# A change to a kernel

A Trainium2 kernel in Tile for eight cores. Each change is traced through the code before it is run; then its result is given, and at the end why.

## The inputs

From the reference program:

~~~python
kernel_name = 'mk_seq_postln_d1_jaxref_r2_eff1e5'
_drawn_inputs = setup_float32
def setup_float32(seed: int=0):
    np.random.seed(seed)
    _w = jnp.asarray
    def _L0_attn_setup():
        import jax, jax.numpy as jnp
        import numpy as np
        import math
        NUM_RFS = 512
        DIM = 512
        OUT_DIM = 512
        B, S = (4, 1024)
        def _rfs(xw, ab, AB, gs):
            dot_products = jnp.einsum('...d,rd->...r', xw, ab[:, None] * gs)
            correction = (0.5 * jnp.sum(xw * xw, axis=-1))[..., None] * (ab * ab)
            return 1.0 / math.sqrt(NUM_RFS) * AB * jnp.exp(dot_products - correction)
        key = jax.random.key(0)
        k1, k2, k3, k4 = jax.random.split(key, 4)
        x = jax.random.normal(k1, (B, S, DIM), dtype=jnp.float32) * 0.03
        input_weights = jax.random.normal(k2, (OUT_DIM, DIM), dtype=jnp.float32) * 0.03
        xis = jax.random.uniform(k3, (NUM_RFS,), dtype=jnp.float32) * 0.5
        proj_matrix = jax.random.normal(k4, (NUM_RFS, DIM), dtype=jnp.float32)
        return {'x': x, 'input_weights': input_weights, 'xis': xis, 'proj_matrix': proj_matrix}
    _L0_attn_in = _L0_attn_setup()
    def _L0_ffn_setup():
        import jax, jax.numpy as jnp
        import numpy as np
        INPUT_SIZE = 512
        OUTPUT_SIZE = 512
        key = jax.random.key(0)
        kx, kt, kp, ktn, kpn = jax.random.split(key, 5)
        x = jax.random.normal(kx, (8, 1024, INPUT_SIZE), dtype=jnp.float32)
        theta = jax.random.normal(kt, (INPUT_SIZE, OUTPUT_SIZE), dtype=jnp.float32) * 0.02
        phi = jax.random.normal(kp, (INPUT_SIZE, OUTPUT_SIZE), dtype=jnp.float32) * 0.02
        theta_noise = jax.random.normal(ktn, (INPUT_SIZE, OUTPUT_SIZE), dtype=jnp.float32) * 0.01
        phi_noise = jax.random.normal(kpn, (INPUT_SIZE, OUTPUT_SIZE), dtype=jnp.float32) * 0.01
        return {'x': x, 'theta': theta, 'phi': phi, 'theta_noise': theta_noise, 'phi_noise': phi_noise}
    _L0_ffn_in = _L0_ffn_setup()
    _d = {'L0_attn_x': _L0_attn_in['x'], 'L0_attn_input_weights': _L0_attn_in['input_weights'], 'L0_attn_xis': _L0_attn_in['xis'], 'L0_attn_proj_matrix': _L0_attn_in['proj_matrix'], 'L0_ffn_theta': _L0_ffn_in['theta'], 'L0_ffn_phi': _L0_ffn_in['phi'], 'L0_ffn_theta_noise': _L0_ffn_in['theta_noise'], 'L0_ffn_phi_noise': _L0_ffn_in['phi_noise']}
    _x0 = _d['L0_attn_x']
    _d['L0_attn_x'] = jax.random.normal(jax.random.fold_in(jax.random.key(0), 1), (4, 2048, 512), dtype=_x0.dtype)
    del _x0
    return _d
def setup_float32(seed=0):
    import zlib
    import numpy as np
    out = dict(_drawn_inputs(seed))
    spreads = {}
    factors = {'L0_ffn_theta': 8.0, 'L0_ffn_theta_noise': 8.0}
    for name, (base, spread) in spreads.items():
        noise = np.random.default_rng([zlib.crc32(name.encode()), seed]).standard_normal(out[name].shape)
        drawn = base * np.exp(spread * noise) if base else spread * noise
        out[name] = jnp.asarray(drawn.astype(out[name].dtype))
    for name, factor in factors.items():
        out[name] = (out[name] * factor).astype(out[name].dtype)
    return out
def setup_inputs():
    return {k: jnp.asarray(v).astype(jnp.bfloat16) for k, v in setup_float32(0).items()}
~~~

## The kernel

This version passes the check below.

~~~python
import math
from concourse import bass, mybir
from concourse.libnrt import PhysicalAddress, get_dma_mask_from_physical, logical_to_physical_core_id
ALL = ("core_a", "core_b", "hbm")
ACT = mybir.ActivationFunctionType
ALU = mybir.AluOpType
BF16 = mybir.dt.bfloat16
F32 = mybir.dt.float32
NARMS = 128
FULL, LEFT, RIGHT = slice(0, 512), slice(0, 256), slice(256, 512)
PIECES = [(j, FULL, ((1,), (4, 5), (2, 3), (6, 7))) for j in range(6)]
PIECES += [(j, cl, ((1,), (2, 3, 4, 5, 6, 7))) for j in (6, 7) for cl in (LEFT, RIGHT)]
CHUNKS = []
NSEMS = 0
for _j, _cl, _gr in PIECES:
    CHUNKS.append((_j, _cl, NSEMS, _gr))
    NSEMS += len(_gr)
def input_shard_spec():
    return {
        "L0_attn_x": (("core_a", "core_b"), "hbm", None),
        "L0_attn_input_weights": (ALL, None),
        "L0_ffn_theta": (None, ALL),
        "L0_ffn_phi": (None, ALL),
        "L0_ffn_theta_noise": (None, ALL),
        "L0_ffn_phi_noise": (None, ALL),
    }
def kernel(tc, ins, outs):
    nc = tc.nc
    x = ins["L0_attn_x"]
    w = ins["L0_attn_input_weights"]
    xis = ins["L0_attn_xis"]
    g = ins["L0_attn_proj_matrix"]
    out = outs[0]
    out_v = out[:, :, :].rearrange("b (h p j) d -> p (b h) j d", h=2, p=128, j=8)
    groups = [list(range(8))]
    PI = math.pi
    NJ = 8
    EPS = 1e-5
    with (
        tc.sbuf_pool(name="const", bufs=1) as cp,
        tc.sbuf_pool(name="work", bufs=3) as wp,
        tc.psum_pool(name="ps", bufs=2) as pp,
    ):
        xs = cp.tile([128, NJ, 512], BF16, name="xs")
        xv = x[0, :, :].rearrange("(p j) d -> p j d", j=NJ)
        gs = cp.tile([128, 4, 512], BF16, name="gs")
        gv = g[:, :].rearrange("(t p) d -> p t d", p=128)
        ws = cp.tile([64, 512], BF16, name="ws")
        tp = cp.tile([128, 2, 2, 4, 64], BF16, name="tp")
        abc = cp.tile([128, 4], BF16, name="abc")
        abr = cp.tile([128, 512], BF16, name="abr")
        tpn = ["theta", "theta_noise", "phi", "phi_noise"]
        def load_tp(eng, i):
            eng.dma_start(out=tp[:, i // 2, i % 2], in_=ins["L0_ffn_" + tpn[i]][:, :].rearrange("(k p) o -> p k o", p=128))
        nc.sync.dma_start(out=xs[:, 0:2], in_=xv[:, 0:2])
        nc.scalar.dma_start(out=gs[:, 0:2], in_=gv[:, 0:2])
        nc.sync.dma_start(out=xs[:, 2:4], in_=xv[:, 2:4])
        nc.scalar.dma_start(out=gs[:, 2:4], in_=gv[:, 2:4])
        nc.sync.dma_start(out=ws[:], in_=w[:, :])
        nc.sync.dma_start(out=abr[:], in_=xis[None, :].to_broadcast([128, 512]))
        nc.sync.dma_start(out=abc[:], in_=xis[:].rearrange("(t p) -> p t", p=128))
        for i in range(4):
            load_tp(nc.sync, i)
        nc.sync.dma_start(out=xs[:, 4:8], in_=xv[:, 4:8])
        warm = cp.tile([128, 128], BF16, name="warm")
        ident = cp.tile([128, 128], BF16, name="ident")
        mean1 = cp.tile([128, 128], F32, name="mean1")
        nega = cp.tile([128, 512], BF16, name="nega")
        ab = cp.tile([128, 4], F32, name="ab")
        nac = cp.tile([128, 4], F32, name="nac")
        xb = cp.tile([128, 512], F32, name="xb")
        z = cp.tile([128, 4, 512], F32, name="z")
        bia = cp.tile([128, 4], F32, name="bia")
        gT = cp.tile([128, 4, 512], BF16, name="gT")
        wT = cp.tile([128, 4, 64], BF16, name="wT")
        xT = cp.tile([128, 4, 1024], BF16, name="xT")
        x4 = cp.tile([128, 4, 1024], BF16, name="x4")
        x2 = cp.tile([128, 2, 1024], BF16, name="x2")
        xsq = cp.tile([128, 1024], BF16, name="xsq")
        w4 = cp.tile([128, 4, 64], BF16, name="w4")
        w2 = cp.tile([128, 2, 64], BF16, name="w2")
        wsq = cp.tile([128, 64], BF16, name="wsq")
        ang = cp.tile([128, 2, 256], F32, name="ang")
        rnd = cp.tile([128, 2, 256], F32, name="rnd")
        trig = cp.tile([128, 2, 4, 64], F32, name="trig")
        cs_mine = cp.tile([128, 2, 4, 64], BF16, name="cs_mine")
        w_mine = cp.tile([128, 4, 64], BF16, name="w_mine")
        w_all = cp.tile([128, 4, 8, 64], BF16, name="w_all")
        cs_all = cp.tile([128, 8, 8, 64], BF16, name="cs_all")
        recv = cp.tile([128, 7, NJ, 512], BF16, name="recv")
        fT = cp.tile([128, 4, 1024], BF16, name="fT")
        yT = cp.tile([128, 4, 1024], BF16, name="yT")
        res = cp.tile([128, NJ, 512], BF16, name="res")
        blk = lambda b: slice(b * 512, (b + 1) * 512)
        c128 = lambda k: slice(k * 128, (k + 1) * 128)
        MAGIC = 12582912.0
        tsum = cp.tile([128, 2, 2, 64], F32, name="tsum")
        junk = cp.tile([128, 1], F32, name="junk")
        tpv = tp[:].rearrange("p a b k o -> p a b (k o)")
        def transpose_x(j, tag):
            pt = pp.tile([128, 4, 128], BF16, name="pt", tag=tag)
            for k in range(4):
                nc.tensor.transpose(pt[:, k], xs[:, j, c128(k)], ident[:])
            nc.vector.tensor_copy(xT[:, :, c128(j)], pt[:])
        def transpose_g(t, tag):
            pt = pp.tile([128, 4, 128], BF16, name="ptg", tag=tag)
            for k in range(4):
                nc.tensor.transpose(pt[:, k], gs[:, t, c128(k)], ident[:])
            nc.scalar.copy(gT[:, :, c128(t)], pt[:])
        def square_x(eng, sl):
            eng.tensor_tensor(x4[:, :, sl], xT[:, :, sl], xT[:, :, sl], ALU.mult)
        def sumsq_x(b):
            sl = blk(b)
            nc.vector.tensor_tensor(x2[:, :, sl], x4[:, 0:2, sl], x4[:, 2:4, sl], ALU.add)
            nc.vector.tensor_tensor(xsq[:, sl], x2[:, 0, sl], x2[:, 1, sl], ALU.add)
        def feat_main(ps, b, t, last=False):
            for k in range(4):
                nc.tensor.matmul(ps, gT[:, k, c128(t)], xT[:, k, blk(b)], start=(k == 0), stop=last and k == 3)
        def feat_corr(ps, b, t):
            nc.tensor.matmul(ps, nega[:, c128(t)], xsq[:, blk(b)], start=False, stop=True)
        def feat_exp(ps, b, t):
            nc.scalar.activation(fT[:, t, blk(b)], ps, ACT.Exp, bias=bia[:, t : t + 1], scale=ab[:, t : t + 1])
        def stage2(q, h):
            ps = pp.tile([128, 2, 256], F32, name="ps2", tag="mm")
            sl = slice(q * 256, (q + 1) * 256)
            for i in range(2):
                o = 2 * h + i
                for t in range(4):
                    nc.tensor.matmul(
                        ps[:, i], w_all[:, t, 2 * o : 2 * o + 2, :].rearrange("p a f -> p (a f)"), fT[:, t, sl],
                        start=(t == 0), stop=(t == 3),
                    )
            return ps
        def stage2_add(ps, q, h):
            sl = slice(q * 256, (q + 1) * 256)
            nc.vector.tensor_tensor(yT[:, 2 * h : 2 * h + 2, sl], ps[:], xT[:, 2 * h : 2 * h + 2, sl], ALU.add)
        class Tile3:
            def __init__(self, j, cuts):
                self.j, self.cuts, self.halves = j, cuts, len(cuts) - 1
                self.ri = []
                self.sq = None
            def alloc(self):
                self.sq = wp.tile([128, 2, 512], BF16, name="sq")
                self.s = wp.tile([128, 512], BF16, name="s")
                self.h = wp.tile([128, 512], BF16, name="h")
                self.u = wp.tile([128, 512], BF16, name="u")
                self.yj = wp.tile([128, 512], BF16, name="yj")
                self.acc = wp.tile([128, 4], F32, name="acc")
                self.st = wp.tile([128, 2, 6], F32, name="st")
                self.mv = wp.tile([128, 2], F32, name="mv")
                self.sm = wp.tile([128, 4], F32, name="sm")
                self.rr = wp.tile([128, 1], F32, name="rr")
            def cl(self, hf):
                return slice(self.cuts[hf], self.cuts[hf + 1])
            def mm(self, hf):
                self.ri.append(pp.tile([128, 2, 512], F32, name="ri", tag="ri"))
                cl = self.cl(hf)
                for k in range(4):
                    lhs = yT[:, k, c128(self.j)]
                    for i in range(2):
                        rhs = cs_all[:, 4 * i + k].rearrange("p r o -> p (r o)")[:, cl]
                        nc.tensor.matmul(self.ri[hf][:, i, cl], lhs, rhs, start=(k == 0), stop=(k == 3))
            def ypm(self):
                self.yp = pp.tile([128, 512], BF16, name="yp", tag="yp" if self.j < 6 else "mm")
                for k in range(4):
                    nc.tensor.transpose(self.yp[:, c128(k)], yT[:, k, c128(self.j)], ident[:])
            def square(self, hf):
                cl = self.cl(hf)
                nc.scalar.activation(self.sq[:, :, cl], self.ri[hf][:, :, cl], ACT.Square)
            def add(self, hf):
                cl = self.cl(hf)
                nc.vector.tensor_tensor(self.s[:, cl], self.sq[:, 0, cl], self.sq[:, 1, cl], ALU.add)
            def sqrt(self, hf):
                cl = self.cl(hf)
                nc.scalar.activation(self.h[:, cl], self.s[:, cl], ACT.Sqrt, accum_out=self.acc[:, hf : hf + 1])
            def ysq(self):
                nc.scalar.activation(self.yj[:], self.yp[:], ACT.Square, scale=512.0**-0.5, accum_out=self.acc[:, 2:3])
            def resid(self, hf):
                cl = self.cl(hf)
                nc.vector.tensor_tensor(self.u[:, cl], self.h[:, cl], self.yp[:, cl], ALU.add)
            def bn(self, hf):
                nc.vector.bn_stats(self.st[:, hf], self.u[:, self.cl(hf)])
            def aggr(self):
                if self.halves == 2:
                    nc.vector.tensor_tensor(self.acc[:, 0:1], self.acc[:, 0:1], self.acc[:, 1:2], ALU.add)
                nc.vector.bn_aggr(self.mv[:], self.st[:, 0 : self.halves].rearrange("p a f -> p (a f)"))
            def sa(self):
                acc, sm, mv = self.acc, self.sm, self.mv
                nc.vector.tensor_scalar(sm[:, 0:1], acc[:, 0:1], -1.0 / 512, mv[:, 0:1], ALU.mult, ALU.add)
                nc.vector.tensor_scalar(sm[:, 1:2], mv[:, 1:2], EPS * EPS, None, ALU.add)
            def sb(self):
                acc, sm = self.acc, self.sm
                nc.vector.tensor_scalar(sm[:, 2:3], sm[:, 0:1], sm[:, 0:1], acc[:, 2:3], ALU.mult, ALU.subtract)
            def sd(self):
                nc.scalar.activation(self.sm[:, 3:4], self.sm[:, 2:3], ACT.Sqrt, bias=self.sm[:, 1:2], scale=-EPS)
            def recip(self):
                nc.vector.reciprocal(self.rr[:], self.sm[:, 3:4])
            def norm(self):
                nc.vector.tensor_scalar(
                    res[:, self.j], self.u[:], self.mv[:, 0:1], self.rr[:], ALU.subtract, ALU.mult
                )
        with (
            tc.manual_schedule(engines={mybir.EngineType.PE, mybir.EngineType.DVE, mybir.EngineType.Activation, mybir.EngineType.Pool}),
            tc.collective(
                replica_groups=groups, shared_outs=[w_all[:], cs_all[:], recv[:]], sems=2 + NSEMS
            ) as cc,
        ):
            nc.vector.memset(warm[:], 1.0)
            nc.gpsimd.affine_select(
                out=ident[:], in_=warm[:], pattern=[[-1, 128]], compare_op=ALU.is_equal, fill=0.0, base=0,
                channel_multiplier=1,
            )
            nc.vector.memset(mean1[:], 1.0 / 512)
            nc.scalar.activation(junk[:], warm[:, 0:1], ACT.Exp)
            pwm = pp.tile([128, 512], F32, name="pwm", tag="mm")
            for i in range(22):
                nc.tensor.matmul(pwm[:, :128], warm[:], warm[:], start=True, stop=True)
            transpose_x(0, "yp")
            transpose_x(1, "mm")
            square_x(nc.vector, slice(0, 256))
            transpose_g(0, "yp")
            transpose_g(1, "mm")
            transpose_x(2, "yp")
            transpose_x(3, "mm")
            ptw = pp.tile([128, 4, 64], BF16, name="ptw", tag="yp")
            for k in range(4):
                nc.tensor.transpose(ptw[:, k], ws[:, c128(k)], ident[:64, :64])
            nc.vector.tensor_scalar(nega[:], abr[:], -0.5, None, ALU.mult)
            nc.vector.tensor_copy(wT[:], ptw[:])
            nc.vector.tensor_copy(ab[:], abc[:])
            nc.vector.tensor_tensor(w4[:], wT[:], wT[:], ALU.mult)
            nc.vector.tensor_scalar(bia[:], ab[:], -0.5 * math.log(512.0), None, ALU.add)
            nc.vector.tensor_scalar(nac[:], ab[:], -0.5, None, ALU.mult)
            nc.vector.tensor_tensor(w2[:], w4[:, 0:2], w4[:, 2:4], ALU.add)
            square_x(nc.vector, slice(256, 512))
            nc.vector.tensor_tensor(wsq[:], w2[:, 0], w2[:, 1], ALU.add)
            sumsq_x(0)
            transpose_g(2, "mm")
            transpose_g(3, "yp")
            p0 = []
            def main0(t):
                if t % 2 == 0:
                    p0.append(pp.tile([128, 2, 512], F32, name="pr", tag="ri"))
                feat_main(p0[-1][:, t % 2], 0, t)
            main0(0)
            main0(1)
            eng = nc.gpsimd
            for i in range(2):
                eng.tensor_tensor(ang[:, i], tpv[:, i, 0], tpv[:, i, 1], ALU.add)
                eng.tensor_scalar(ang[:, i], ang[:, i], 1.0 / (2 * PI), 0.25 * (1 - i), ALU.mult, ALU.add)
            pw = pp.tile([128, 4, 64], F32, name="pw", tag="mm")
            for tt in range(4):
                for k in range(4):
                    nc.tensor.matmul(pw[:, tt], gT[:, k, c128(tt)], wT[:, k], start=(k == 0), stop=False)
                nc.tensor.matmul(pw[:, tt], nega[:, c128(tt)], wsq[:], start=False, stop=True)
            for tt in range(4):
                nc.scalar.activation(
                    w_mine[:, tt], pw[:, tt], ACT.Exp, bias=bia[:, tt : tt + 1], scale=ab[:, tt : tt + 1]
                )
            iw = cc.remote_dma_broadcast_einops(
                w_all[:], w_mine[:], remote_sem=cc.sems[0], repeat="R p t f -> S p t R f"
            )
            nc.vector.tensor_scalar(rnd[:], ang[:], MAGIC, MAGIC, ALU.add, ALU.subtract)
            nc.vector.tensor_tensor(ang[:], ang[:], rnd[:], ALU.subtract)
            nc.scalar.activation(
                trig[:].rearrange("p a k o -> p (a k o)"), ang[:].rearrange("p a f -> p (a f)"), ACT.Sin, scale=6.283185
            )
            nc.scalar.activation(junk[:], warm[:, 0:1], ACT.Exp)
            for i in range(2):
                nc.gpsimd.tensor_tensor(tsum[:, i], trig[:, :, 2 * i], trig[:, :, 2 * i + 1], ALU.add)
            nc.gpsimd.tensor_tensor(tsum[:, 0], tsum[:, 0], tsum[:, 1], ALU.add)
            main0(2)
            main0(3)
            for j in range(4, 8):
                transpose_x(j, "yp" if j % 2 else "mm")
            for t in range(4):
                feat_corr(p0[t // 2][:, t % 2], 0, t)
            for t in range(4):
                feat_exp(p0[t // 2][:, t % 2], 0, t)
            square_x(nc.gpsimd, slice(512, 640))
            square_x(nc.vector, slice(640, 1024))
            p1 = [pp.tile([128, 512], F32, name="ps1", tag="yp")[:] for _ in range(2)]
            feat_main(p1[0], 1, 0, True)
            pm = pp.tile([128, 2, 64], F32, name="pm", tag="mm")
            nc.tensor.matmul(pm[:], mean1[:], tsum[:, 0], start=True, stop=True)
            nc.vector.tensor_tensor(
                cs_mine[:], trig[:], pm[:].unsqueeze(2).to_broadcast([128, 2, 4, 64]), ALU.subtract
            )
            ic = cc.remote_dma_broadcast_einops(
                cs_all[:], cs_mine[:].rearrange("p a k o -> p (a k) o"), remote_sem=cc.sems[1],
                repeat="R p t f -> S p t R f",
            )
            cc.wait_inc(cc.sems[0], iw, acquire=[w_all[:]])
            cc.wait_inc(cc.sems[1], ic, acquire=[cs_all[:]])
            sumsq_x(1)
            feat_main(p1[1], 1, 1, True)
            pr1 = pp.tile([128, 2, 512], F32, name="pr", tag="ri")
            p1 += [pr1[:, 0], pr1[:, 1]]
            feat_main(p1[2], 1, 2, True)
            pq = pp.tile([128, 2, 512], F32, name="pq", tag="ri")
            nc.tensor.matmul(pq[:, 0], warm[:], xsq[:, blk(1)], start=True, stop=True)
            nc.scalar.copy(xb[:], pq[:, 0])
            feat_main(p1[3], 1, 3, True)
            def correct1(t):
                nc.vector.scalar_tensor_tensor(z[:, t], xb[:], nac[:, t : t + 1], p1[t], ALU.mult, ALU.add)
            T = [Tile3(j, (0, 512) if j < NJ - 1 else (0, 320, 512)) for j in range(NJ)]
            order = """
                cz0 s2_0_0 ex0 cz1 s2_0_1 a2_0_0 ex1 cz2 s2_1_0 a2_0_1 ex2 cz3 s2_1_1 a2_1_0 ex3 mm0 a2_1_1 tl
                yp0 sq0 mm1 ysq0 add0 sqrt0 yp1 sq1 u0 s2_2_0 bn0 ysq1 add1 mm2 aggr0 a2_2_0 sqrt1 sa0 u1 sb0
                bn1 sd0 yp2 sq2 s2_2_1 rc0 aggr1 nm0 sa1 ysq2 sb1 mm3 add2 sd1 a2_2_1 sqrt2 rc1 nm1 u2 bn2 yp3
                sq3 s2_3_0 aggr2 sa2 ysq3 sb2 add3 mm4 a2_3_0 sd2 sqrt3 rc2 nm2 u3 bn3 yp4 sq4 s2_3_1 aggr3 sa3
                sb3 ysq4 add4 mm5 a2_3_1 sd3 sqrt4 rc3 nm3 u4 bn4 yp5 sq5 yp6 aggr4 yp7 sa4 mm6 sb4 ysq5 add5
                sd4 sqrt5 rc4 nm4 ysq6 u5 mm7a ysq7 bn5 sq6 aggr5 sa5 sb5 sq7a add6 mm7b sd5 add7a sqrt6 rc5 nm5
                sq7b u6 sqrt7a add7b bn6 sqrt7b u7a aggr6 u7b sa6 bn7b sb6 bn7a sd6 rc6 aggr7 nm6 sa7 sb7 sd7
                rc7 nm7
            """
            half = {"mm": Tile3.mm, "sq": Tile3.square, "add": Tile3.add, "sqrt": Tile3.sqrt, "u": Tile3.resid, "bn": Tile3.bn}
            whole = {
                "yp": Tile3.ypm, "ysq": Tile3.ysq, "aggr": Tile3.aggr, "sa": Tile3.sa, "sb": Tile3.sb, "sd": Tile3.sd,
                "rc": Tile3.recip, "nm": Tile3.norm,
            }
            ps2 = {}
            for op in order.split():
                if op.startswith("cz"):
                    correct1(int(op[2:]))
                elif op.startswith("ex"):
                    feat_exp(z[:, int(op[2:])], 1, int(op[2:]))
                elif op == "tl":
                    nc.scalar.activation(junk[:], warm[:, 0:1], ACT.Sqrt)
                elif op.startswith("s2_"):
                    q, h = map(int, op[3:].split("_"))
                    ps2[q, h] = stage2(q, h)
                elif op.startswith("a2_"):
                    q, h = map(int, op[3:].split("_"))
                    stage2_add(ps2[q, h], q, h)
                else:
                    name = op.rstrip("ab") if op[-1] in "ab" else op
                    name = name.rstrip("0123456789")
                    rest = op[len(name):]
                    if name in half:
                        if T[int(rest[0])].sq is None:
                            T[int(rest[0])].alloc()
                        half[name](T[int(rest[0])], 1 if rest[1:] == "b" else 0)
                    else:
                        if T[int(rest)].sq is None:
                            T[int(rest)].alloc()
                        whole[name](T[int(rest)])
            for arm in tc.SwitchCoreId([mybir.EngineType.Pool, mybir.EngineType.SP], n=NARMS):
                rank = arm.logical % 8
                base = arm.logical - rank
                phys = lambda r: logical_to_physical_core_id(base + r, arm.node_id_4 & 1, trn_type="TRN2")
                pa0 = PhysicalAddress.from_phys(phys(0))
                if rank == 0:
                    cc.wait_entry_barrier(synchronizes=[recv[:]])
                    for c, (j, cl, q, gr) in enumerate(CHUNKS):
                        for q, rs in enumerate(gr, q):
                            total = sum(bin(get_dma_mask_from_physical(phys(r), phys(0))).count("1") for r in rs)
                            cc.wait_inc(
                                cc.sems[2 + q], total, acquire=[recv[:, rs[0] - 1 : rs[-1], j, cl]]
                            )
                    for j, cl, _, gr in CHUNKS:
                        if cl.stop == 512:
                            nc.sync.dma_start(out=out_v[:, 0, j], in_=res[:, j])
                        for rs in gr:
                            nc.sync.dma_start(
                                out=out_v[:, rs[0] : rs[-1] + 1, j, cl], in_=recv[:, rs[0] - 1 : rs[-1], j, cl]
                            )
                else:
                    mask = get_dma_mask_from_physical(arm.pa.phys, phys(0))
                    for j, cl, q, gr in CHUNKS:
                        q += [rank in rs for rs in gr].index(True)
                        cc.remote_dma(
                            recv[:, rank - 1, j, cl], res[:, j, cl], remote_sem=cc.sems[2 + q],
                            pid=pa0.pnc, routing_id=pa0.rid, dma_engine_mask=mask,
                        )
~~~

## The check

Each version is built for the chip and then run in the instruction-level simulator with its race detector on. The run must end, and the outputs must be finite and agree with the reference within bounds. A version can fail by a data race, a semaphore race, a deadlock, NaN or inf, wrong values, a read of memory that it has not written, or a refusal by the build. The simulator fills memory that was never written with NaN and refuses most reads of bytes that still belong to an earlier tile. Tile gives a tile its slot at its first write; tiles of one tag take their slots in the order in which the code first writes them, while other ready work may be reordered; a deadlock over slots is found when the kernel is built.

## Change 1, to the kernel above

~~~diff
--- before.py
+++ after.py
@@ -8,8 +8,9 @@
 F32 = mybir.dt.float32
 NARMS = 128
 FULL, LEFT, RIGHT = slice(0, 512), slice(0, 256), slice(256, 512)
-PIECES = [(j, FULL, ((1,), (4, 5), (2, 3), (6, 7))) for j in range(6)]
-PIECES += [(j, cl, ((1,), (2, 3, 4, 5, 6, 7))) for j in (6, 7) for cl in (LEFT, RIGHT)]
+PIECES = [(0, FULL, ((1,), (2, 3, 4, 5), (6, 7)))]
+PIECES += [(j, FULL, ((1, 2, 3, 4, 5), (6, 7))) for j in range(1, 6)]
+PIECES += [(j, cl, ((1, 2, 3, 4, 5, 6, 7),)) for j in (6, 7) for cl in (LEFT, RIGHT)]
 CHUNKS = []
 NSEMS = 0
 for _j, _cl, _gr in PIECES:
@@ -64,6 +65,7 @@
         nc.sync.dma_start(out=xs[:, 4:8], in_=xv[:, 4:8])
         warm = cp.tile([128, 128], BF16, name="warm")
         ident = cp.tile([128, 128], BF16, name="ident")
+        ident1 = cp.tile([128, 129], BF16, name="ident1")
         mean1 = cp.tile([128, 128], F32, name="mean1")
         nega = cp.tile([128, 512], BF16, name="nega")
         ab = cp.tile([128, 4], F32, name="ab")
@@ -161,9 +163,9 @@
                         rhs = cs_all[:, 4 * i + k].rearrange("p r o -> p (r o)")[:, cl]
                         nc.tensor.matmul(self.ri[hf][:, i, cl], lhs, rhs, start=(k == 0), stop=(k == 3))
             def ypm(self):
-                self.yp = pp.tile([128, 512], BF16, name="yp", tag="yp" if self.j < 6 else "mm")
+                self.yp = pp.tile([128, 4, 129], BF16, name="yp", tag="yp" if self.j < 6 else "mm")
                 for k in range(4):
-                    nc.tensor.transpose(self.yp[:, c128(k)], yT[:, k, c128(self.j)], ident[:])
+                    nc.tensor.matmul(self.yp[:, k], yT[:, k, c128(self.j)], ident1[:], start=True, stop=True)
             def square(self, hf):
                 cl = self.cl(hf)
                 nc.scalar.activation(self.sq[:, :, cl], self.ri[hf][:, :, cl], ACT.Square)
@@ -172,32 +174,34 @@
                 nc.vector.tensor_tensor(self.s[:, cl], self.sq[:, 0, cl], self.sq[:, 1, cl], ALU.add)
             def sqrt(self, hf):
                 cl = self.cl(hf)
-                nc.scalar.activation(self.h[:, cl], self.s[:, cl], ACT.Sqrt, accum_out=self.acc[:, hf : hf + 1])
+                nc.scalar.activation(self.h[:, cl], self.s[:, cl], ACT.Sqrt)
             def ysq(self):
-                nc.scalar.activation(self.yj[:], self.yp[:], ACT.Square, scale=512.0**-0.5, accum_out=self.acc[:, 2:3])
+                nc.scalar.activation(
+                    self.yj[:].rearrange("p (k d) -> p k d", k=4), self.yp[:, :, :128], ACT.Square, scale=512.0**-0.5,
+                    accum_out=self.acc[:, 2:3],
+                )
+            def sy(self):
+                acc, sm = self.acc, self.sm
+                nc.vector.tensor_reduce(acc[:, 0:1], self.yp[:, :, 128], mybir.AxisListType.X, ALU.add)
+                nc.vector.tensor_scalar(acc[:, 1:2], acc[:, 0:1], acc[:, 0:1], -(512.0**-2), ALU.mult, ALU.mult)
+                nc.vector.tensor_scalar(sm[:, 0:1], acc[:, 2:3], acc[:, 1:2], EPS, ALU.add, ALU.add)
+                nc.vector.tensor_scalar(sm[:, 1:2], sm[:, 0:1], EPS, None, ALU.mult)
             def resid(self, hf):
                 cl = self.cl(hf)
-                nc.vector.tensor_tensor(self.u[:, cl], self.h[:, cl], self.yp[:, cl], ALU.add)
+                ks = slice(self.cuts[hf] // 128, self.cuts[hf + 1] // 128)
+                nc.vector.tensor_tensor(
+                    self.u[:, cl].rearrange("p (k d) -> p k d", d=128),
+                    self.h[:, cl].rearrange("p (k d) -> p k d", d=128), self.yp[:, ks, :128], ALU.add,
+                )
             def bn(self, hf):
                 nc.vector.bn_stats(self.st[:, hf], self.u[:, self.cl(hf)])
             def aggr(self):
-                if self.halves == 2:
-                    nc.vector.tensor_tensor(self.acc[:, 0:1], self.acc[:, 0:1], self.acc[:, 1:2], ALU.add)
                 nc.vector.bn_aggr(self.mv[:], self.st[:, 0 : self.halves].rearrange("p a f -> p (a f)"))
-            def sa(self):
-                acc, sm, mv = self.acc, self.sm, self.mv
-                nc.vector.tensor_scalar(sm[:, 0:1], acc[:, 0:1], -1.0 / 512, mv[:, 0:1], ALU.mult, ALU.add)
-                nc.vector.tensor_scalar(sm[:, 1:2], mv[:, 1:2], EPS * EPS, None, ALU.add)
-            def sb(self):
-                acc, sm = self.acc, self.sm
-                nc.vector.tensor_scalar(sm[:, 2:3], sm[:, 0:1], sm[:, 0:1], acc[:, 2:3], ALU.mult, ALU.subtract)
             def sd(self):
-                nc.scalar.activation(self.sm[:, 3:4], self.sm[:, 2:3], ACT.Sqrt, bias=self.sm[:, 1:2], scale=-EPS)
-            def recip(self):
-                nc.vector.reciprocal(self.rr[:], self.sm[:, 3:4])
+                nc.scalar.activation(self.rr[:], self.mv[:, 1:2], ACT.Sqrt, bias=self.sm[:, 1:2])
             def norm(self):
                 nc.vector.tensor_scalar(
-                    res[:, self.j], self.u[:], self.mv[:, 0:1], self.rr[:], ALU.subtract, ALU.mult
+                    res[:, self.j], self.u[:], self.mv[:, 0:1], self.rr[:], ALU.subtract, ALU.divide
                 )
         with (
             tc.manual_schedule(engines={mybir.EngineType.PE, mybir.EngineType.DVE, mybir.EngineType.Activation, mybir.EngineType.Pool}),
@@ -211,6 +215,8 @@
                 channel_multiplier=1,
             )
             nc.vector.memset(mean1[:], 1.0 / 512)
+            nc.gpsimd.tensor_copy(ident1[:, :128], ident[:])
+            nc.gpsimd.memset(ident1[:, 128:129], 1.0)
             nc.scalar.activation(junk[:], warm[:, 0:1], ACT.Exp)
             pwm = pp.tile([128, 512], F32, name="pwm", tag="mm")
             for i in range(22):
@@ -306,18 +312,17 @@
             T = [Tile3(j, (0, 512) if j < NJ - 1 else (0, 320, 512)) for j in range(NJ)]
             order = """
                 cz0 s2_0_0 ex0 cz1 s2_0_1 a2_0_0 ex1 cz2 s2_1_0 a2_0_1 ex2 cz3 s2_1_1 a2_1_0 ex3 mm0 a2_1_1 tl
-                yp0 sq0 mm1 ysq0 add0 sqrt0 yp1 sq1 u0 s2_2_0 bn0 ysq1 add1 mm2 aggr0 a2_2_0 sqrt1 sa0 u1 sb0
-                bn1 sd0 yp2 sq2 s2_2_1 rc0 aggr1 nm0 sa1 ysq2 sb1 mm3 add2 sd1 a2_2_1 sqrt2 rc1 nm1 u2 bn2 yp3
-                sq3 s2_3_0 aggr2 sa2 ysq3 sb2 add3 mm4 a2_3_0 sd2 sqrt3 rc2 nm2 u3 bn3 yp4 sq4 s2_3_1 aggr3 sa3
-                sb3 ysq4 add4 mm5 a2_3_1 sd3 sqrt4 rc3 nm3 u4 bn4 yp5 sq5 yp6 aggr4 yp7 sa4 mm6 sb4 ysq5 add5
-                sd4 sqrt5 rc4 nm4 ysq6 u5 mm7a ysq7 bn5 sq6 aggr5 sa5 sb5 sq7a add6 mm7b sd5 add7a sqrt6 rc5 nm5
-                sq7b u6 sqrt7a add7b bn6 sqrt7b u7a aggr6 u7b sa6 bn7b sb6 bn7a sd6 rc6 aggr7 nm6 sa7 sb7 sd7
-                rc7 nm7
+                yp0 sq0 mm1 ysq0 add0 sqrt0 yp1 sq1 u0 s2_2_0 bn0 ysq1 add1 mm2 aggr0 a2_2_0 sqrt1 u1 sy0
+                bn1 sd0 yp2 sq2 s2_2_1 aggr1 nm0 ysq2 sy1 mm3 add2 sd1 a2_2_1 sqrt2 nm1 u2 bn2 yp3
+                sq3 s2_3_0 aggr2 ysq3 sy2 add3 mm4 a2_3_0 sd2 sqrt3 nm2 u3 bn3 yp4 sq4 s2_3_1 aggr3
+                sy3 ysq4 add4 mm5 a2_3_1 sd3 sqrt4 nm3 u4 bn4 yp5 sq5 yp6 aggr4 yp7 mm6 sy4 ysq5 add5
+                sd4 sqrt5 nm4 ysq6 u5 mm7a ysq7 bn5 sq6 aggr5 sy5 sq7a add6 mm7b sd5 add7a sqrt6 nm5
+                sq7b u6 sqrt7a add7b bn6 sqrt7b u7a aggr6 u7b bn7b sy6 bn7a sd6 aggr7 nm6 sy7 sd7
+                nm7
             """
             half = {"mm": Tile3.mm, "sq": Tile3.square, "add": Tile3.add, "sqrt": Tile3.sqrt, "u": Tile3.resid, "bn": Tile3.bn}
             whole = {
-                "yp": Tile3.ypm, "ysq": Tile3.ysq, "aggr": Tile3.aggr, "sa": Tile3.sa, "sb": Tile3.sb, "sd": Tile3.sd,
-                "rc": Tile3.recip, "nm": Tile3.norm,
+                "yp": Tile3.ypm, "ysq": Tile3.ysq, "aggr": Tile3.aggr, "sy": Tile3.sy, "sd": Tile3.sd, "nm": Tile3.norm,
             }
             ps2 = {}
             for op in order.split():
~~~

### Trace

1. Hunks in order.
   - `PIECES`: rank groups are merged, so `NSEMS`, the `recv` acquire ranges and the output DMAs change.
   - `ident1`: a new SBUF tile `[128, 129]` BF16.
   - `ypm`: the PSUM tile becomes `[128, 4, 129]` BF16 (tags "yp" and "mm" as before), and four transposes become four matmuls against `ident1`.
   - `sqrt` loses `accum_out`. `ysq` reads `yp[:, :, :128]`. A new `sy` reads column 128. `resid` uses three-dimensional views.
   - `aggr` loses its add. `sa`, `sb` and `recip` go. `sd` writes `rr`, and `norm` divides.
   - Two Pool instructions fill `ident1`.
   - The `order` string and the `whole` table are rewritten.

2. `PIECES` and semaphores. Piece 0 has 3 groups, pieces 1 to 5 have 2 each, and the four half pieces have 1 each, so `NSEMS` = 3 + 10 + 4 = 17. Before, it was 6·4 + 4·2 = 32. `sems=2 + NSEMS` follows.
   - First trip: j=0 uses indices 0, 1, 2. Rank 4 finds `[False, True, False].index(True)` = 1, giving `cc.sems[3]`.
   - Middle: j=3 starts at q = 3 + 2·2 = 7. Rank 6 takes 8, and rank 0 waits on `2 + 8`.
   - Last: j=7 RIGHT uses q = 16, `cc.sems[18]`, which is index 18 of 19.

   Do the acquired slices match what is sent? For (1,2,3,4,5), `recv[:, rs[0] - 1 : rs[-1]]` is slots 0 to 4, where ranks 1 to 5 write `rank - 1`. `total` sums the mask bits over those same ranks, so each wait needs every contributor. `out_v[:, 1:6]` has 5 entries against 5 slots. This hunk closes.

3. `ident1` fill. `nc.gpsimd.tensor_copy(ident1[:, :128], ident[:])` reads what `affine_select` wrote on Pool just before, each partition mapping to itself, and Tile tracks the dependency. `memset(ident1[:, 128:129], 1.0)` fills the last column. Both operands are SBUF, which Pool may access. All 129 columns are written before `yp0`, so no unwritten read arises. The new tile's data is 258 bytes a partition; the constant tiles hold far more.

4. `ypm`. The lines are `self.yp = pp.tile([128, 4, 129], BF16, ...)` and `nc.tensor.matmul(self.yp[:, k], yT[:, k, c128(self.j)], ident1[:], start=True, stop=True)`. Contraction is 128, the output is 128 by 129, and the tile is 4·129·2 = 1032 bytes, inside one 2 KiB bank. The arithmetic is sound: column 128 is the row sum of the piece of y.

   Is the output dtype legal? The previous instruction was a transpose, which may write its input dtype. This one is an ordinary matmul. The Trainium skill's PSUM page says that on trn2 TensorE writes fp32 to PSUM, with transposes as the exception; bf16 matmul output is given only for a later chip. It also says that a write starting in PSUM must have a 4-byte dtype. Moreover slice k=1 starts at byte 258 and k=3 at byte 774, neither a multiple of 4. The operand breaks the stated write rule for all eight tiles, beginning with `yp0`. Whether the builder's own matmul check raises at that point is not printed, so this is a strong suspicion rather than a settled stop.

5. Bank flags in the same tile. Each of the four matmuls has `start=True`, which clears the bits of the whole bank but not the data. No group accumulates after it, so the four columns blocks keep their values. Nothing is lost there.

6. `resid`. The lines are `ks = slice(self.cuts[hf] // 128, self.cuts[hf + 1] // 128)` and `self.u[:, cl].rearrange("p (k d) -> p k d", d=128)`. The cuts come from `(0, 512) if j < NJ - 1 else (0, 320, 512)`, a context line that the diff leaves alone.
   - j=0, hf=0: cl = 0:512, `ks` = 0:4, view `[128, 4, 128]`; `yp[:, 0:4, :128]` agrees.
   - j=3: the same.
   - j=7, hf=0 (`u7a`): cl = 0:320 and `ks` = 0 : 320 // 128 = 0:2. The rearrange must split 320 by d=128; 320 = 2·128 + 64, so no whole k exists.
   - j=7, hf=1 (`u7b`): cl = 320:512, 192 columns, which also does not split by 128, while `ks` = 2:4 names 256 columns.

   Could a floored k save it? Even then columns 256 to 319 of `u` would go unwritten for hf=0, and 2 blocks would be compared with 1 for hf=1. `order` does contain `u7a` and `u7b`, and `half` dispatches both with hf 0 and 1, so the call is reached while the kernel is traced. The split is impossible at build time, before any simulation.

7. `sy` and the removed blocks. `sy` writes `acc[:, 0:1]` from `yp[:, :, 128]`, then `acc[:, 1:2]`, `sm[:, 0:1]` and `sm[:, 1:2]`; `acc[:, 2:3]` comes from `ysq`, which precedes `sy` for every j (`ysq0` … `sy0`, `ysq7` … `sy7`). Dropping the `sqrt` accumulator leaves no reader of it. The variance of y plus EPS, times EPS, is added to the variance of u under the root, which is the same quantity the old `sa`, `sb` and `sd` formed. `rr` is now a root, and `norm` divides by it. `sd` needs `mv` from `aggr` and `sm` from `sy`: `aggr0` and `sy0` both stand before `sd0`, and `aggr7 … sy7 sd7` is the last case. The dataflow holds.

8. Slots under the new order. Tag "yp" has two slots: `yp2` needs `yp0` released, whose readers `ysq0`, `u0` and `sy0` all stand before `yp2`; `yp5` needs `yp3`, whose last reader `sy3` stands earlier. Tiles 6 and 7 take "mm" after the last `a2_3_1`. No slot cycle shows.

9. Weighing. The communication, statistics and slot changes hold. Two build-level faults remain: the bf16 matmul output into PSUM at 258-byte steps, met first in trace order if the builder checks it, and the split of 320 columns by 128 in `u7a`, which cannot be formed at all. Both point the same way, and both come before any simulated instruction. The forecast is that the build refuses the kernel.

Verdict before the run: the build refuses it (chance of passing: 2 in 100).

### Result

The version was refused by the build.

~~~text
AssertionError: matmul output must be fp32 out.dtype=bfloat16
~~~

## Trying a fix

Step 4 found it: `ypm` matmuls into a bfloat16 `yp`. As fp32, 4·129 columns need 2064 bytes, over one 2048-byte bank, and all eight banks are taken. Transposes plus a VectorE row sum supply the same values; flat 512-column views also cure step 6's 320 split.

~~~diff
--- before.py
+++ after.py
@@ -66,5 +66,4 @@
         warm = cp.tile([128, 128], BF16, name="warm")
         ident = cp.tile([128, 128], BF16, name="ident")
-        ident1 = cp.tile([128, 129], BF16, name="ident1")
         mean1 = cp.tile([128, 128], F32, name="mean1")
         nega = cp.tile([128, 512], BF16, name="nega")
@@ -164,7 +163,7 @@
                         nc.tensor.matmul(self.ri[hf][:, i, cl], lhs, rhs, start=(k == 0), stop=(k == 3))
             def ypm(self):
-                self.yp = pp.tile([128, 4, 129], BF16, name="yp", tag="yp" if self.j < 6 else "mm")
+                self.yp = pp.tile([128, 512], BF16, name="yp", tag="yp" if self.j < 6 else "mm")
                 for k in range(4):
-                    nc.tensor.matmul(self.yp[:, k], yT[:, k, c128(self.j)], ident1[:], start=True, stop=True)
+                    nc.tensor.transpose(self.yp[:, c128(k)], yT[:, k, c128(self.j)], ident[:])
             def square(self, hf):
                 cl = self.cl(hf)
@@ -178,10 +177,10 @@
             def ysq(self):
                 nc.scalar.activation(
-                    self.yj[:].rearrange("p (k d) -> p k d", k=4), self.yp[:, :, :128], ACT.Square, scale=512.0**-0.5,
+                    self.yj[:], self.yp[:], ACT.Square, scale=512.0**-0.5,
                     accum_out=self.acc[:, 2:3],
                 )
             def sy(self):
                 acc, sm = self.acc, self.sm
-                nc.vector.tensor_reduce(acc[:, 0:1], self.yp[:, :, 128], mybir.AxisListType.X, ALU.add)
+                nc.vector.reduce_sum(acc[:, 0:1], self.yp[:], axis=mybir.AxisListType.X)
                 nc.vector.tensor_scalar(acc[:, 1:2], acc[:, 0:1], acc[:, 0:1], -(512.0**-2), ALU.mult, ALU.mult)
                 nc.vector.tensor_scalar(sm[:, 0:1], acc[:, 2:3], acc[:, 1:2], EPS, ALU.add, ALU.add)
@@ -189,9 +188,5 @@
             def resid(self, hf):
                 cl = self.cl(hf)
-                ks = slice(self.cuts[hf] // 128, self.cuts[hf + 1] // 128)
-                nc.vector.tensor_tensor(
-                    self.u[:, cl].rearrange("p (k d) -> p k d", d=128),
-                    self.h[:, cl].rearrange("p (k d) -> p k d", d=128), self.yp[:, ks, :128], ALU.add,
-                )
+                nc.vector.tensor_tensor(self.u[:, cl], self.h[:, cl], self.yp[:, cl], ALU.add)
             def bn(self, hf):
                 nc.vector.bn_stats(self.st[:, hf], self.u[:, self.cl(hf)])
@@ -216,6 +211,4 @@
             )
             nc.vector.memset(mean1[:], 1.0 / 512)
-            nc.gpsimd.tensor_copy(ident1[:, :128], ident[:])
-            nc.gpsimd.memset(ident1[:, 128:129], 1.0)
             nc.scalar.activation(junk[:], warm[:, 0:1], ACT.Exp)
             pwm = pp.tile([128, 512], F32, name="pwm", tag="mm")
~~~

Only transposes now write bfloat16 to PSUM, and `yp` takes 1024 bytes of its bank. `reduce_sum` over 512 columns gives the sum that `sy` squares, and `resid` takes the 320 and 192 column halves without a split. `sy` still stands before each reuse of a slot. The risks left are the call forms of `reduce_sum` and `ALU.divide`, which the first fault hid; the merged semaphore groups count correctly. Chance of passing: 85 in 100.

The patched version stopped with an error in the simulator.

~~~text
concourse.bass_interp.WorkerFailure: Worker process crashed during simulation: 1 (exit code 1), 2 (exit code 1), 3 (exit code 1), 4 (exit code 1), 5 (exit code 1), 6 (exit code 1), 7 (exit code 1), 8 (exit code 1)
Worker 1 raised NotImplementedError: DVE TensorScalarPtr wait:S[Activation_88]>=28 out=[dt.bfloat16@res_149_set:[[4096, 128], [1, 512]]] in=[dt.bfloat16@u_418_set:[[512, 128], [1, 512]], dt.float32@mv_422_set:[[2, 128], [1, 1]], dt.float32@rr_424_set:[[1, 128], [1, 1]]] op0=AluOpType.subtract reverse0=False op1=AluOpType.divide reverse1=False apply_transpose=False is_tensor_scalar_addr=False is_scalar_tensor_tensor=False is_tensor_tensor_scan=False negate_second_output=False  update:S[DVE_88]++1 layer=timed_kernel: divide has no VectorE implementation on trn2 (neuron-cc rejects it); use GpSimd
(The other workers' errors are in this exception's `raised`, and on stderr.)
~~~

### A second try, on top of the first

The first fault is gone: the build now passes, and another fault that it hid shows in the simulator. The visible message, from worker 1, names a DVE `TensorScalarPtr` with output `res_149_set`, inputs `u_418_set`, `mv_422_set` and `rr_424_set`, and `op1=AluOpType.divide`, and says that divide has no VectorE implementation on trn2. That is the instruction in `norm`. The change set it off by dropping `recip` and replacing `ALU.mult` with `ALU.divide`, while `sd` writes the root itself into `rr`. All workers 1 to 8 crashed; the others' texts are not printed. A repair has to supply the reciprocal of `rr` and a multiply. Placing `nc.vector.reciprocal` inside `norm`, with output in the now unused `sm[:, 3:4]`, keeps both on VectorE and leaves `order` alone. No other printed line divides.

~~~diff
--- before.py
+++ after.py
@@ -196,6 +196,7 @@
                 nc.scalar.activation(self.rr[:], self.mv[:, 1:2], ACT.Sqrt, bias=self.sm[:, 1:2])
             def norm(self):
+                nc.vector.reciprocal(self.sm[:, 3:4], self.rr[:])
                 nc.vector.tensor_scalar(
-                    res[:, self.j], self.u[:], self.mv[:, 0:1], self.rr[:], ALU.subtract, ALU.divide
+                    res[:, self.j], self.u[:], self.mv[:, 0:1], self.sm[:, 3:4], ALU.subtract, ALU.mult
                 )
         with (
~~~

The reciprocal and the subtract-multiply pair are forms that the passing kernel ran. `sm[:, 3:4]` has no other user, and every `sm` slot is reused only after the `nm` of its earlier tile: `nm0` precedes `sy3`, and `nm4` precedes `sy7`. The build passed with the same order and space. The remaining risk is a fault after `norm`, in the merged semaphore groups or the values; the counts and the variance algebra both close. Chance of passing: 92 in 100.

The patched version passed the check.

The run confirms the merged groups, `sy`, the flat `resid` and the reciprocal together in the simulator; none was tested alone, and the patched version was not run on a chip. The patch cures both faults and adds no order. It gives up the row sum from TensorE, with `ident1`, and the division in `norm`; `sy` now sums 512 columns on VectorE. No other printed place needs the mend.

## Why change 1 failed

Two rules decide the case. A plain matmul on trn2 must write fp32 to PSUM, while a transpose writes its input dtype; the first comes from the message, and the Trainium skill's PSUM page agrees with both. The kernel before the change was protected because `nc.tensor.transpose` wrote its BF16 `yp`. Only one plain matmul in the version had such an output, and the build most likely stopped at `yp0`, the first one traced.

The second rule comes from the simulator: VectorE on trn2 has no divide. The build let `norm` through, so the fault showed only when the instruction ran. Before the change, `recip` ran on VectorE and `norm` multiplied by its result.

On a chip. The build refuses this version, so no program exists and nothing reaches a chip.

The trace in hindsight. The forecast was right, and step 4 decided it. It left open whether the builder checks the dtype; the message settles that it does. Steps 7 and 9 passed the statistics as sound: the algebra holds, but neither asked whether VectorE can divide, and the first try's run stopped there. Step 6's fault was not reached: 320 = 2·128 + 64 and 192 = 128 + 64, so neither half of tile 7 divides by `d=128`; that the build would refuse it was not run. The patched version lacks it, since `resid` there uses `self.yp[:, cl]` directly. Recounted: 17 semaphores after against 32 before, byte offsets 258 and 774, 1032 bytes a tile, `cc.sems[18]` the last of 19; all hold.

To carry over. When a PE transpose is replaced by an ordinary matmul, check the PSUM tile's dtype: on trn2 the transpose may keep BF16, while the matmul needs fp32. When an operation is replaced by another, check also that its engine implements the new one: VectorE on trn2 has a reciprocal but no divide.
